# A change to a kernel

A Trainium2 kernel in raw Bass. Each change is traced through the code before it is run; then its result is given, and at the end why.

## The inputs

From the reference program:

~~~python
kernel_name = 'mk_vit_tower_d2_tok_img1024_r4_e45bf7'
~~~

The reference program's inputs, by name, type and shape:

~~~text
x: float32 [32, 3, 96, 96]
L0_tok_W_lin: float32 [256, 768]
L0_tok_b_lin: float32 [256]
L0_tok_class_token: float32 [1, 1, 256]
L0_tok_position_embeddings: float32 [1, 37, 256]
L0_attn_wq: float32 [16, 64, 256]
L0_attn_wk: float32 [16, 64, 256]
L0_attn_wv: float32 [16, 64, 256]
L0_attn_wo: float32 [256, 1024]
L0_ffn_w1: float32 [256, 1024]
L0_ffn_b1: float32 [1024]
L0_ffn_w2: float32 [1024, 256]
L0_ffn_b2: float32 [256]
L1_attn_Wq: float32 [256, 1024]
L1_attn_Wk: float32 [256, 1024]
L1_attn_Wv: float32 [256, 1024]
L1_attn_Wo: float32 [1024, 256]
L1_attn_bo: float32 [256]
L1_ffn_gate_weight: float32 [8, 256]
L1_ffn_w1: float32 [8, 1024, 256]
L1_ffn_b1: float32 [8, 1024]
L1_ffn_w2: float32 [8, 256, 1024]
L1_ffn_b2: float32 [8, 256]
~~~

## The kernel

This version passes the check below. Parts that the changes do not touch are left out, as marked.

~~~python
from contextlib import ExitStack
import concourse.bass as bass
from concourse import mybir
F32 = mybir.dt.float32
F32R = mybir.dt.float32r
BF16 = mybir.dt.bfloat16
I32 = mybir.dt.int32
ALU = mybir.AluOpType
ACT = mybir.ActivationFunctionType
AX_X = mybir.AxisListType.X
P = 128
B, C, IMG, PATCH = 32, 3, 96, 16
SIDE = IMG // PATCH
TOK = SIDE * SIDE + 1
D = 256
KD = D // P
KF = C * PATCH * PATCH // P
HEADS, DH = 16, 64
HD = HEADS * DH
KO = HD // P
FF = 1024
KH = FF // P
E = 8
TOPK = 4 * 256 * 6
NLOG = B * TOK * E
GI = 3
GW = GI * TOK + 1
NG = -(-B // GI)
NTOK = [min(GI, B - g * GI) * TOK for g in range(NG)]
T = (NG - 1) * GW + NTOK[-1]
GC = 3
CW = GC * GW
NC = -(-NG // GC)
CHUNKS = [(c * CW, min(CW, T - c * CW)) for c in range(NC)]
GROUPS = [list(range(c * GC, min((c + 1) * GC, NG))) for c in range(NC)]
QH = 4
NQ = HEADS // QH
QUADS = [(c, g, t) for c in range(NC) for g in GROUPS[c] for t in range(NQ)]
EPS = 1e-5
UNIT = 256.0
MAGIC = 1.5 * 2.0 ** 23
KNOT = 64.0
MAGIC_KNOT = MAGIC * KNOT
# ... lines 44 to 51 left out
S_B2M = S_B1M + E * KH
S_GATE = S_B2M + KD * E
S_END = S_GATE + KD * E
PIECE = KD * 1024
WSLOTS = 4
def vit_tower(nc, x, w_lin, weights, small, ident_in, mask_in, out):
    with ExitStack() as ctx:
        def sb(name, shape, dt=F32):
            return ctx.enter_context(nc.sbuf_tensor(name, shape, dt))
        def sem(name):
            return ctx.enter_context(nc.semaphore(name))
        h = sb("h", [P, KD, T])
        xn = sb("xn", [P, 2, KD, T], F32R)
        wslot = sb("wslot", [P, WSLOTS, 2, PIECE], F32R)
        raw = sb("raw", [P, 2, PIECE])
        hid = sb("hid", [P, 2, 2, KH * CW], F32R)
        work = sb("work", [P, HEADS, CW])
        vbuf = sb("vbuf", [P, 2, HD])
        probs = sb("probs", [P, 3, QH * GW])
        probsT = sb("probsT", [P, 2, QH * GW])
        xc = sb("xc", [P, 2, KD, CW])
        sq = sb("sq", [P, KD, CW])
        rs = sb("rs", [P, CW])
        rt = sb("rt", [P, CW])
        prm = sb("prm", [P, S_END])
# ... lines 77 to 79 left out
        gateR = sb("gateR", [P, 2, KD * E], F32R)
        ident = sb("ident", [P, P])
        identb = sb("identb", [P, P], BF16)
        maskf = sb("maskf", [P, 2, GW])
# ... lines 84 to 91 stand in the diff
        rsum = sb("rsum", [P, 4 * QH])
        logits = sb("logits", [P, NG * E])
        keys = sb("keys", [P, NG * E])
# ... lines 95 to 100 left out
        found = sb("found", [P, 1], I32)
        tryb = sb("tryb", [P, 1], I32)
        newb = sb("newb", [P, 1], I32)
        bank = {n: ctx.enter_context(nc.psum_tensor(n, [P, 512], F32))
                for n in ("D0", "D1", "S0", "S1", "T0", "T1", "O0", "O1")}
        BD = [bank["D0"], bank["D1"]]
        BS = [bank["S0"], bank["S1"]]
        BT = [bank["T0"], bank["T1"]]
        BO = [bank["O0"], bank["O1"]]
        BH = BD + BS
        small_in = sem("small_in")
        mats_in = sem("mats_in")
# ... lines 113 to 119 stand in the diff
        pool_line = sem("pool_line")
        consts = sem("consts")
        params = sem("params")
        masks = sem("masks")
        emb_mm = sem("emb_mm")
        h_set = sem("h_set")
        pads = sem("pads")
        ln_mean = [sem(f"ln_mean{n}") for n in range(4)]
        ln_xc = [sem(f"ln_xc{n}") for n in range(4)]
        ln_sq = [sem(f"ln_sq{n}") for n in range(4)]
        ln_var = [sem(f"ln_var{n}") for n in range(4)]
        ln_ln = [sem(f"ln_ln{n}") for n in range(4)]
        ln_rs = [sem(f"ln_rs{n}") for n in range(4)]
# ... lines 133 to 139 stand in the diff
        s_mm = [sem(f"s_mm{n}") for n in range(2)]
# ... lines 141 to 149 left out
        h_attn = [sem(f"h_attn{n}") for n in range(2)]
        ff1_mm = sem("ff1_mm")
        ff_t = sem("ff_t")
# ... lines 153 to 155 left out
        ff_knot = sem("ff_knot")
        ff_y0 = sem("ff_y0")
        ff_y1 = sem("ff_y1")
# ... lines 159 to 164 stand in the diff
        ff2_mm = sem("ff2_mm")
        ff2_ev = sem("ff2_ev")
        h_ff = sem("h_ff")
        log_mm = sem("log_mm")
# ... lines 169 to 172 left out
        gb_act = sem("gb_act")
# ... lines 174 to 177 left out
        m2_mm = sem("m2_mm")
        m_y = sem("m_y")
        h_moe = sem("h_moe")
        stored = sem("stored")
        FIRST_W = 1 + NC
        NSTART = FIRST_W + 2
        NPIECE = FIRST_W + len(weights)
        def piece_split(i):
            return (start_split, i + 1) if i < NSTART else (pool_split, i - NSTART + 1)
# ... lines 187 to 195 left out
        def place_free(i):
            if i < FIRST_W:
                return (emb_mm, KD * (i - 2)) if i >= 3 else None
            j = i - FIRST_W
            if j < WSLOTS - 1:
                return None
            return [(emb_mm, KD * NC),
                    (qk_mm[0], 16 * (NC - 1) + 8), (qk_mm[0], 16 * NC), (v_mm[0], 2 * NG), (out_mm[0], KD * NC),
                    (ff1_mm, KH * NC), (ff2_mm, KD * NC),
                    (qk_mm[1], 16 * (NC - 1) + 8), (qk_mm[1], 16 * NC), (v_mm[1], 2 * NG), (out_mm[1], KD * NC),
                    ][j - 3] if j < 14 else ((m1_mm, m2_mm)[j % 2], (KH, KD)[j % 2] * NC * ((j - 14) // 2 + 1))
        W_QKVO = [0, 6]
        W_FF, W_MOE = 4, 10
# ... lines 209 to 214 left out
        def cols(g):
            return slice(g * GW, g * GW + NTOK[g])
        def ff_bufs(s):
            w = CHUNKS[s // KH][1]
            return [work[:, 5 * (s % 3) + k, 0:w] for k in range(5)]
        def ff_pool_diff(pool, s):
# ... lines 221 to 226 stand in the diff
            nc.gpsimd.tensor_tensor(y0, y0, v, ALU.add).then_inc(ff_sum, 1)
        def moe_add(pool, e, c, dc):
            a, w = CHUNKS[c]
            j = (e * NC + c) * KD + dc
            pool.wait_ge(m_y, j + 1)
            if j >= KD * NC:
# ... lines 233 to 238 stand in the diff
            return work[:, 4 + j % 4, :]
        def moe_gate(e, c):
            return work[:, 8 + (e % 2) * NC + c, :]
        def heads_out(k, c, t, a, nt):
            m = QH * (t // 2)
# ... lines 244 to 249 stand in the diff
            sp.dma_start(prm[:, :], small).then_inc(small_in, 16)
            for i in range(NPIECE):
                if i >= 2:
                    sp.wait_ge(*piece_split(i - 2))
# ... lines 254 to 268 left out
            for c, (a, w) in enumerate(CHUNKS):
                sp.wait_ge(h_moe, KD * NC * (E - 1) + KD * (c + 1))
                sp.dma_start(out[:, :, a:a + w], h[:, :, a:a + w]).then_inc(stored, 16)
            sp.wait_ge(stored, 16 * NC)
        @block.gpsimd
# ... lines 274 to 326 stand in the diff
                        pe.wait_ge(h_set, KD * (c - 1) + dc + 1)
                    wl = [wslot[:, WSLOTS - 1, k, 0:KF * D].rearrange("p (a n) -> p a n", n=D) for k in range(2)]
                    split_products(pe, BD[dc][:, 0:w],
# ... lines 330 to 358 stand in the diff
                    a, w = CHUNKS[c]
                    pe.wait_ge(ln_out[n], c + 1)
                    for m in range(2 * KO):
                        j = 2 * KO * c + m
# ... lines 363 to 383 stand in the diff
                                       lambda i: normed(i, cols(g)),
                                       lambda i: [weight(v_w, k, HD)[:, i, half * 512:(half + 1) * 512]
                                                  for k in range(2)], KD, v_mm[l])
                def scores(q):
# ... lines 388 to 395 stand in the diff
                    pe.matmul(bank4, identb[0:nt, 0:nt], maskb[0:nt, l, :, 0:nt], start=True, stop=False,
                              skip_group_check=True)
                    r = DH * (t % 2)
                    for i, hd in enumerate(heads(t)):
                        mm = pe.matmul(BS[q % 2][0:nt, i * GW:i * GW + nt],
                                       work[r:r + DH, hd // 2, a:a + nt], work[r:r + DH, KO + hd // 2, a:a + nt],
                                       start=False, stop=(i == QH - 1), skip_group_check=True)
                    mm.then_inc(s_mm[l], 1)
                def transposes(q):
# ... lines 405 to 410 stand in the diff
                        mm = pe.transpose(BT[q % 2][0:nt, i * GW:i * GW + nt],
                                          probs[0:nt, q % 3, i * GW:i * GW + nt], ident[0:nt, 0:nt])
                    mm.then_inc(t_mm[l], 1)
# ... lines 414 to 439 left out
                for c in range(NC):
                    project_qk(c)
                    mine = [q for q in range(len(QUADS)) if QUADS[q][0] == c]
                    for q in mine + [mine[-1] + 1, mine[-1] + 2, mine[-1] + 3]:
# ... lines 444 to 448 left out
                            transposes(q - 2)
# ... lines 450 to 459 stand in the diff
                if c == 0:
                    wait_weight(pe, W_FF)
                for m in range(KH):
# ... lines 463 to 471 stand in the diff
                if c == 0:
                    wait_weight(pe, W_FF + 1)
                for dc in range(KD):
                    if c >= 1:
                        pe.wait_ge(ff2_ev, KD * (c - 1) + dc + 1)
# ... lines 477 to 497 stand in the diff
                          stop=True).then_inc(cnt_mm, 1)
            def moe_up(e, c):
                a, w = CHUNKS[c]
                if c == 0:
                    wait_weight(pe, W_MOE + 2 * e)
                for m in range(KH):
                    s = (e * NC + c) * KH + m
                    if s >= 4:
                        pe.wait_ge(m_gelu, s - 3)
# ... lines 507 to 515 stand in the diff
                    if j >= 2:
                        pe.wait_ge(gb_act, j - 1)
# ... lines 518 to 524 left out
            def moe_down(e, c):
# ... lines 526 to 530 left out
                for dc in range(KD):
                    if j >= 1:
                        pe.wait_ge(m_y, KD * (j - 1) + dc + 1)
# ... lines 534 to 544 stand in the diff
                    spread_gates(e)
                if n >= 1:
                    moe_down(*steps[n - 1])
            moe_down(*steps[-1])
        @block.scalar
        def _(act):
            done = [0]
            def link(ins):
                done[0] += 1
                ins.then_inc(act_line, 1)
                act.wait_ge(act_line, done[0])
            def high_part(i):
                act.wait_ge(raw_in[i % 2], 16 * (i // 2 + 1))
                if place_free(i):
                    act.wait_ge(*place_free(i))
                nc.scalar.activation(piece_place(i)[0], raw[:, i % 2, 0:piece_size(i)],
                                     ACT.Copy).then_inc(high_ready, 1)
            for i in range(FIRST_W):
# ... lines 563 to 592 stand in the diff
                        act.wait_ge(o_mm[l], NQ * (g - 1))
                    nc.scalar.activation(vbuf[0:NTOK[g], g % 2, 0:512], BD[0][0:NTOK[g], :],
                                         ACT.Copy).then_inc(v_act[l], 1)
# ... lines 596 to 607 left out
                def high_out(pair):
# ... lines 609 to 613 left out
                    nc.scalar.activation(heads_out(0, c, t, a, nt), out_pair(pair, nt),
# ... lines 615 to 620 stand in the diff
                            move_v(QUADS[q][1])
                        if q in mine:
# ... lines 623 to 633 stand in the diff
                if s >= 3:
                    act.wait_ge(ff_sum, s - 2)
                nc.scalar.activation(v, BH[s % 4][:, 0:CHUNKS[s // KH][1]], ACT.Identity,
                                     bias=b1u[:, s % KH:s % KH + 1], scale=UNIT).then_inc(ff_t, 1)
            def ff_shape(s):
# ... lines 639 to 644 left out
                nc.scalar.activation(v, v, ACT.Relu, scale=0.25).then_inc(ff_relu, 1)
# ... lines 646 to 663 stand in the diff
                    act.wait_ge(gb_mm, j + 1)
                    if e >= 2:
                        act.wait_ge(m_y, KD * ((e - 2) * NC + c + 1))
                    nc.scalar.activation(moe_gate(e, c)[:, 0:w], BT[j % 2][:, 0:w], ACT.Copy).then_inc(gb_act, 1)
            for s in range(E * NC * KH):
# ... lines 669 to 679 stand in the diff
            done = [0]
# ... lines 681 to 684 left out
            def link(ins):
                dve.wait_ge(dve_line, tick(ins))
# ... lines 687 to 705 left out
            def set_h(c):
                for dc in range(KD):
                    dve.wait_ge(emb_mm, KD * c + dc + 1)
                    for g in GROUPS[c]:
                        ni = NTOK[g] // TOK
                        a = g * GW - CHUNKS[c][0]
                        ins = nc.vector.tensor_tensor(
                            h[:, dc, cols(g)].rearrange("p (i n) -> p i n", n=TOK),
# ... lines 714 to 719 stand in the diff
            for c in range(NC):
# ... lines 721 to 726 stand in the diff
                for i in range(QH):
                    ins = nc.vector.tensor_copy(maskb[:, l, i, :], maskf[:, l, :])
            ins.then_inc(masks, 1)
# ... lines 730 to 766 stand in the diff
                        dve.wait_ge(o_mm[l], NQ * (g - 1))
                    nc.vector.tensor_copy(vbuf[0:NTOK[g], g % 2, 512:HD], BD[1][0:NTOK[g], :]).then_inc(v_dve[l], 1)
# ... lines 769 to 803 left out
                def add_out(c):
                    a, w = CHUNKS[c]
                    for dc in range(KD):
                        dve.wait_ge(out_mm[l], KD * c + dc + 1)
                        if l == 0:
                            ins = nc.vector.tensor_tensor(h[:, dc, a:a + w], BD[dc][:, 0:w], h[:, dc, a:a + w],
                                                          ALU.add)
                        else:
                            ins = nc.vector.scalar_tensor_tensor(
                                h[:, dc, a:a + w], BD[dc][:, 0:w], prm[:, S_BO + dc:S_BO + dc + 1],
# ... lines 814 to 820 stand in the diff
# ... lines 821 to 827 left out
# ... lines 828 to 838 stand in the diff
                dve.wait_ge(ff_t, s + 1)
                nc.vector.tensor_scalar(v, v, MAGIC, MAGIC, ALU.add, ALU.subtract).then_inc(ff_v, 1)
# ... lines 841 to 855 stand in the diff
                v, a, kn, y0, y1 = ff_bufs(s)
                c, m = s // KH, s % KH
                w = CHUNKS[c][1]
# ... lines 859 to 866 left out
            def ff_out(c):
                a, w = CHUNKS[c]
                for dc in range(KD):
                    dve.wait_ge(ff2_mm, KD * c + dc + 1)
                    t = rt[:, 0:w]
                    nc.vector.tensor_scalar(t, BO[dc][:, 0:w], b2u[:, dc:dc + 1], MAGIC, ALU.add,
                                            ALU.add).then_inc(ff2_ev, 1)
                    dve.wait_ge(ff2_ev, KD * c + dc + 1)
# ... lines 875 to 880 stand in the diff
                if s >= 1:
                    ff_interp(s - 1)
                if s < NS:
# ... lines 884 to 902 stand in the diff
                    link(nc.vector.tensor_scalar(tryb[:, :], found[:, :], 1 << bit, None, ALU.bitwise_or))
                src, than = (logits, 0.0) if i == 0 else (keys, tryb[:, 0:1].bitcast(F32))
                nc.vector.tensor_scalar(below[:, :], src[:, :], than, None, ALU.is_lt, ALU.add,
                                        accum_out=count[:, i % 2:i % 2 + 1]).then_inc(cnt_ready, 1)
                dve.wait_ge(cnt_mm, i + 1)
                total = BT[1][:, 0:1]
                if i == 0:
                    link(nc.vector.tensor_scalar(sign[:, :], total, TOPK / D, -2.0, ALU.is_ge, ALU.mult))
                    link(nc.vector.tensor_scalar(sign[:, :], sign[:, :], 1.0, None, ALU.add))
                    link(nc.vector.tensor_scalar(rank[:, :], sign[:, :], (2 * TOPK - NLOG - 1) / (2 * D),
                                                 (NLOG + 1) / (2 * D), ALU.mult, ALU.add))
                    for rows, a, b in ((NTOK[0], 0, full), (NTOK[-1], full, NG * E)):
                        link(nc.vector.tensor_scalar(keys[0:rows, a:b], logits[0:rows, a:b], sign[0:rows, 0:1],
                                                     None, ALU.mult))
                else:
                    link(nc.vector.tensor_scalar(newb[:, :], total, rank[:, 0:1], float(1 << bit), ALU.is_lt,
                                                 ALU.mult))
                    link(nc.vector.tensor_tensor(found[:, :], found[:, :], newb[:, :], ALU.bitwise_or))
            def gate():
                link(nc.vector.tensor_scalar(kth[:, :], found[:, :].bitcast(F32), sign[:, 0:1], None, ALU.mult))
                link(nc.vector.scalar_tensor_tensor(gates[0:NTOK[0], 0:full], logits[0:NTOK[0], 0:full],
                                                    kth[0:NTOK[0], 0:1], logits[0:NTOK[0], 0:full],
                                                    ALU.is_ge, ALU.mult))
                nc.vector.scalar_tensor_tensor(gates[0:NTOK[-1], full:], logits[0:NTOK[-1], full:],
                                               kth[0:NTOK[-1], 0:1], logits[0:NTOK[-1], full:],
                                               ALU.is_ge, ALU.mult).then_inc(gates_ready, 1)
            def moe_split(s):
# ... lines 930 to 933 left out
                if j >= 2:
                    dve.wait_ge(m2_mm, KD * (j - 1))
                high, low = (hid[:, j % 2, k, m * CW:m * CW + w] for k in range(2))
                nc.vector.tensor_copy(high, moe_g(s)[:, 0:w]).then_inc(m_high, 1)
# ... lines 938 to 962 stand in the diff
# ... lines 963 to 1007 left out
~~~

## The check

Each version is built for the chip and then run in the instruction-level simulator with its race detector on. The run must end, and the outputs must be finite and agree with the reference within bounds. A version can fail by a data race, a semaphore race, a deadlock, NaN or inf, wrong values, a read of memory that it has not written, or a refusal by the build. The simulator fills memory that was never written with NaN and refuses most reads of bytes that still belong to an earlier tile.

## Change 1, to the kernel above

~~~diff
--- before.py
+++ after.py
@@ -84,8 +84,8 @@
         maskb = sb("maskb", [P, 2, QH, GW], BF16)
         mean_w = sb("mean_w", [P, P])
         c_eps = sb("c_eps", [P, 1])
-        c_zero = sb("c_zero", [P, 1])
-        c_knot = sb("c_knot", [P, 1])
+        c_knot0 = sb("c_knot0", [P, 1])
+        c_knot1 = sb("c_knot1", [P, 1])
         negmax = sb("negmax", [P, 4 * QH])
         maxes = sb("maxes", [P, 4 * QH])
         sums = sb("sums", [P, 4 * QH])
@@ -113,7 +113,6 @@
         raw_in = [sem("raw_in0"), sem("raw_in1")]
         high_ready = sem("high_ready")
         start_split = sem("start_split")
-        pool_high = sem("pool_high")
         pool_split = sem("pool_split")
         dve_line = sem("dve_line")
         act_line = sem("act_line")
@@ -133,7 +132,6 @@
         ln_out = [sem(f"ln_out{n}") for n in range(4)]
         qk_mm = [sem(f"qk_mm{n}") for n in range(2)]
         qk_act = [sem(f"qk_act{n}") for n in range(2)]
-        qk_dve = [sem(f"qk_dve{n}") for n in range(2)]
         v_mm = [sem(f"v_mm{n}") for n in range(2)]
         v_act = [sem(f"v_act{n}") for n in range(2)]
         v_dve = [sem(f"v_dve{n}") for n in range(2)]
@@ -159,6 +157,7 @@
         ff_dy = sem("ff_dy")
         ff_frac = sem("ff_frac")
         ff_lin = sem("ff_lin")
+        y0_gated = sem("y0_gated")
         ff_q = sem("ff_q")
         ff_sum = sem("ff_sum")
         ff_hid = sem("ff_hid")
@@ -221,6 +220,9 @@
             v, a, kn, y0, y1 = ff_bufs(s)
             pool.wait_ge(ff_y1, s + 1)
             nc.gpsimd.tensor_tensor(y1, y1, y0, ALU.subtract).then_inc(ff_dy, 1)
+            pool.wait_ge(ff_dy, s + 1)
+            pool.wait_ge(ff_frac, s + 1)
+            nc.gpsimd.tensor_tensor(a, a, y1, ALU.mult).then_inc(ff_lin, 1)
         def ff_pool_sum(pool, s):
             v, a, kn, y0, y1 = ff_bufs(s)
             pool.wait_ge(ff_q, s + 1)
@@ -233,6 +235,17 @@
                 pool.wait_ge(h_moe, j - KD * NC + 1)
             nc.gpsimd.tensor_tensor(h[:, dc, a:a + w], h[:, dc, a:a + w], moe_y(j)[:, 0:w],
                                     ALU.add).then_inc(h_moe, 1)
+        def moe_first(pool, j):
+            c, dc = j // KD, j % KD
+            a, w = CHUNKS[c]
+            pool.wait_ge(gb_act, c + 1)
+            pool.wait_ge(m_y, j + 1)
+            y = moe_y0(j)[:, 0:w]
+            nc.gpsimd.tensor_tensor(y, y, moe_gate(0, c)[:, 0:w], ALU.mult).then_inc(y0_gated, 1)
+            pool.wait_ge(y0_gated, j + 1)
+            nc.gpsimd.tensor_tensor(h[:, dc, a:a + w], h[:, dc, a:a + w], y, ALU.add).then_inc(h_moe, 1)
+        def moe_y0(j):
+            return vbuf[:, j // 3, j % 3 * CW:(j % 3 + 1) * CW] if j < 6 else probs[:, j - 6, 0:CW]
         def moe_g(s):
             return work[:, s % 4, :]
         def moe_y(j):
@@ -244,6 +257,8 @@
             return hid[:, c % 2, k, :].rearrange("p (m n) -> p m n", n=CW)[:, m:m + QH, a:a + nt]
         def out_pair(pair, nt):
             return BO[pair % 2][:, 0:QH * GW].rearrange("p (m n) -> p m n", n=GW)[:, :, 0:nt]
+        def qk_sides(l, c):
+            return [(2 * l, 2), (2 * l, 3)] if c == 0 else [(2 * l + 1, c - 1)]
         block = ctx.enter_context(nc.Block())
         @block.sync
         def _(sp):
@@ -274,53 +289,55 @@
         def _(pool):
             nc.gpsimd.memset(mean_w[:, :], 1.0 / D).then_inc(consts, 1)
             nc.gpsimd.memset(c_eps[:, :], EPS).then_inc(consts, 1)
-            nc.gpsimd.memset(c_zero[:, :], 0.0).then_inc(consts, 1)
-            nc.gpsimd.memset(c_knot[:, :], -KNOT / UNIT).then_inc(consts, 1)
+            nc.gpsimd.memset(c_knot0[:, :], MAGIC_KNOT / UNIT).then_inc(consts, 1)
+            nc.gpsimd.memset(c_knot1[:, :], (MAGIC_KNOT - KNOT) / UNIT).then_inc(consts, 1)
             nc.gpsimd.memset(logits[:, :], BIG).then_inc(consts, 1)
             nc.gpsimd.memset(keys[:, :], BIG).then_inc(consts, 1)
             nc.gpsimd.memset(gates[:, :], 0.0).then_inc(consts, 1)
             def split(i):
-                pool.wait_ge(raw_in[i % 2], 16 * (i // 2 + 1))
-                if place_free(i):
-                    pool.wait_ge(*place_free(i))
+                pool.wait_ge(high_ready, i + 1)
                 high, low = piece_place(i)
-                nc.gpsimd.tensor_copy(high, raw[:, i % 2, :]).then_inc(pool_high, 1)
-                pool.wait_ge(pool_high, i - NSTART + 1)
                 nc.gpsimd.tensor_tensor(low, raw[:, i % 2, :], high.bitcast(F32),
                                         ALU.subtract).then_inc(pool_split, 1)
-            for i in range(NSTART, FIRST_W + 6):
+            for i in range(NSTART, FIRST_W + W_FF + 2):
                 split(i)
             for s in range(KH * NC + 1):
+                if s in (KH + 3, 2 * KH + 3):
+                    split(FIRST_W + W_FF + 2 + s // KH - 1)
                 if s >= 1:
                     ff_pool_sum(pool, s - 1)
                 if s < KH * NC:
                     ff_pool_diff(pool, s)
-            for i in range(FIRST_W + 6, FIRST_W + W_MOE + 4):
+            for i in range(FIRST_W + 8, FIRST_W + W_MOE + 4):
                 split(i)
-            for e in range(E):
+            for e in range(1, E):
                 for c in range(NC):
-                    if c == 0 and e >= 1 and e + 1 < E:
+                    if c == 0 and e + 1 < E:
                         for i in (2, 3):
                             split(FIRST_W + W_MOE + 2 * e + i)
+                    if e == 1 and c == 0:
+                        for j in range(KD * NC):
+                            moe_first(pool, j)
                     for dc in range(KD):
                         moe_add(pool, e, c, dc)
-        def split_products(pe, psum, w, xs, n, last_sem=None):
+        def split_products(pe, psum, w, xs, n, last_sem, between=None):
             k = 0
             for i in range(n):
                 (wh, wl), (xh, xl) = w(i), xs(i)
                 for a, b in ((wh, xh), (wh, xl), (wl, xh)):
                     mm = pe.matmul(psum, a, b, start=(k == 0), stop=(k == 3 * n - 1))
                     k += 1
-            if last_sem is not None:
-                mm.then_inc(last_sem, 1)
+                if between is not None and i == n // 2 - 1:
+                    between()
+            mm.then_inc(last_sem, 1)
         @block.tensor
         def _(pe):
             def hidden(slot, kk, a, w):
                 return [hid[:, slot, k, kk * CW + a:kk * CW + a + w] for k in range(2)]
             def normed(kk, sl):
                 return [xn[:, k, kk, sl] for k in range(2)]
-            pe.wait_ge(*piece_split(0))
-            for c, (a, w) in enumerate(CHUNKS):
+            def embed(c):
+                a, w = CHUNKS[c]
                 pe.wait_ge(*piece_split(1 + c))
                 for dc in range(KD):
                     if c >= 1:
@@ -330,29 +347,25 @@
                                    lambda i: [t[:, i, dc * P:(dc + 1) * P] for t in wl],
                                    lambda i: [hid[:, c % 2, k, i * w:(i + 1) * w] for k in range(2)],
                                    KF, emb_mm)
-            def layernorm(n, source, per):
-                if n == 0:
-                    pe.wait_ge(consts, 1)
-                def variance(c):
-                    a, w = CHUNKS[c]
-                    pe.wait_ge(ln_sq[n], c + 1)
-                    if c >= 2:
-                        pe.wait_ge(ln_rs[n], c - 1)
-                    for k in range(KD):
-                        mm = pe.matmul(BT[c % 2][:, 0:w], mean_w[:, :], sq[:, k, 0:w],
-                                       start=(k == 0), stop=(k == KD - 1))
-                    mm.then_inc(ln_var[n], 1)
-                for c, (a, w) in enumerate(CHUNKS):
-                    pe.wait_ge(source, per * (c + 1))
-                    if c >= 2:
-                        pe.wait_ge(ln_xc[n], c - 1)
-                    for k in range(KD):
-                        mm = pe.matmul(BS[c % 2][:, 0:w], mean_w[:, :], h[:, k, a:a + w],
-                                       start=(k == 0), stop=(k == KD - 1))
-                    mm.then_inc(ln_mean[n], 1)
-                    if c >= 1:
-                        variance(c - 1)
-                variance(NC - 1)
+            NORMED = [h_set, h_attn[0], h_ff, h_attn[1]]
+            def mean(n, c):
+                a, w = CHUNKS[c]
+                pe.wait_ge(NORMED[n], KD * (c + 1))
+                if c >= 1:
+                    pe.wait_ge(ln_xc[n], c)
+                for k in range(KD):
+                    mm = pe.matmul(BT[0][:, 0:w], mean_w[:, :], h[:, k, a:a + w],
+                                   start=(k == 0), stop=(k == KD - 1))
+                mm.then_inc(ln_mean[n], 1)
+            def variance(n, c):
+                a, w = CHUNKS[c]
+                pe.wait_ge(ln_sq[n], c + 1)
+                if c >= 1:
+                    pe.wait_ge(ln_out[n], c)
+                for k in range(KD):
+                    mm = pe.matmul(BT[1][:, 0:w], mean_w[:, :], sq[:, k, 0:w],
+                                   start=(k == 0), stop=(k == KD - 1))
+                mm.then_inc(ln_var[n], 1)
             def attention(l, n):
                 q_w, k_w, v_w, o_w = (W_QKVO[l] + i for i in range(4))
                 def project_qk(c):
@@ -363,21 +376,30 @@
                         wj = (q_w, k_w)[m // KO]
                         if c == 0 and m % KO == 0:
                             wait_weight(pe, wj)
-                        if j >= 2:
-                            pe.wait_ge((qk_act, qk_dve)[j % 2][l], j // 2)
-                        if m < 2 and c >= 1:
+                        if m >= 4:
+                            pe.wait_ge(qk_act[l], j - 3)
+                        elif m < 2 and c >= 1:
                             pe.wait_ge(h_attn[l], KD * (c - 1) + m + 1)
+                        elif m < 2 and l == 0:
+                            pe.wait_ge(h_set, KD * (NC - 1) + m + 1)
+                        elif l == 1 and c == 0:
+                            pe.wait_ge(ff_t, KH * NC - 3 + m)
                         mc = m % KO
-                        split_products(pe, BD[m % 2][:, 0:w],
+                        split_products(pe, BH[m % 4][:, 0:w],
                                        lambda i: [weight(wj, k, HD)[:, i, mc * P:(mc + 1) * P] for k in range(2)],
                                        lambda i: normed(i, slice(a, a + w)), KD, qk_mm[l])
+                        for k, side in enumerate(qk_sides(l, c)):
+                            if m == 8 * k:
+                                mean(*side)
+                            if m == 8 * k + 4:
+                                variance(*side)
                 def project_v(g):
                     if g == 0:
                         wait_weight(pe, v_w)
                     c = g // GC
                     for half in range(2):
                         if g % GC == 0:
-                            pe.wait_ge((qk_act, qk_dve)[half][l], KO * (c + 1))
+                            pe.wait_ge(qk_act[l], 2 * KO * (c + 1))
                         else:
                             pe.wait_ge((v_act, v_dve)[half][l], g)
                         split_products(pe, BD[half][0:NTOK[g], :],
@@ -388,8 +410,7 @@
                     c, g, t = QUADS[q]
                     nt, a = NTOK[g], g * GW - CHUNKS[c][0]
                     if t == 0 and g % GC == 0:
-                        pe.wait_ge(qk_act[l], KO * (c + 1))
-                        pe.wait_ge(qk_dve[l], KO * (c + 1))
+                        pe.wait_ge(qk_act[l], 2 * KO * (c + 1))
                     if q >= 2:
                         pe.wait_ge(s_exp[l], QH * (q - 1))
                     bank4 = BS[q % 2][0:nt, 0:QH * GW].rearrange("p (h n) -> p h n", h=QH)[:, :, 0:nt]
@@ -405,6 +426,8 @@
                     c, g, t = QUADS[q]
                     nt = NTOK[g]
                     pe.wait_ge(p_norm[l], q + 1)
+                    if t == 0 and g % GC == 0:
+                        pe.wait_ge(ln_out[qk_sides(l, c)[-1][0]], qk_sides(l, c)[-1][1] + 1)
                     if q >= 2:
                         pe.wait_ge(t_dve[l], q - 1)
                     for i in range(QH):
@@ -450,10 +473,18 @@
                         if q - 3 in mine:
                             values(q - 3)
                     project_out(c)
-            layernorm(0, h_set, KD)
+            pe.wait_ge(*piece_split(0))
+            embed(0)
+            embed(1)
+            pe.wait_ge(consts, 1)
+            mean(0, 0)
+            embed(2)
+            variance(0, 0)
+            mean(0, 1)
+            embed(3)
+            variance(0, 1)
             pe.wait_ge(masks, 2)
             attention(0, 0)
-            layernorm(1, h_attn[0], KD)
             def ff_up(c):
                 a, w = CHUNKS[c]
                 pe.wait_ge(ln_out[1], c + 1)
@@ -463,9 +494,17 @@
                     s = KH * c + m
                     if s >= 4:
                         pe.wait_ge(ff_t, s - 3)
+                    elif s < 2:
+                        pe.wait_ge(h_attn[0], KD * (NC - 1) + s + 1)
                     split_products(pe, BH[s % 4][:, 0:w],
                                    lambda i: [weight(W_FF, k, FF)[:, i, m * P:(m + 1) * P] for k in range(2)],
                                    lambda i: normed(i, slice(a, a + w)), KD, ff1_mm)
+                    if c == 0 and m == 0:
+                        mean(1, 3)
+                    if c == 0 and m == 4:
+                        variance(1, 3)
+                    if c >= 2 and m == 5:
+                        mean(2, c - 2)
             def ff_down(c):
                 a, w = CHUNKS[c]
                 pe.wait_ge(ff_hid, KH * (c + 1))
@@ -477,21 +516,23 @@
                     split_products(pe, BO[dc][:, 0:w],
                                    lambda i: [weight(W_FF + 1, k, D)[:, i, dc * P:(dc + 1) * P] for k in range(2)],
                                    lambda i: hidden(c % 2, i, 0, w), KH, ff2_mm)
+                    if c >= 1 and c <= 2 and dc == 0:
+                        variance(2, c - 1)
             for c in range(NC):
                 ff_up(c)
                 if c >= 1:
                     ff_down(c - 1)
             ff_down(NC - 1)
-            layernorm(2, h_ff, KD)
             attention(1, 2)
-            layernorm(3, h_attn[1], KD)
-            pe.wait_ge(params, 5)
-            for g in range(NG):
-                pe.wait_ge(ln_out[3], g // GC + 1)
-                split_products(pe, BO[0][0:NTOK[g], g * E:(g + 1) * E],
-                               lambda i: normed(i, cols(g)),
-                               lambda i: [gateR[:, k, i * E:(i + 1) * E] for k in range(2)], KD,
-                               log_mm)
+            mean(3, 3)
+            def router():
+                pe.wait_ge(params, 5)
+                for g in range(NG):
+                    pe.wait_ge(ln_out[3], g // GC + 1)
+                    split_products(pe, BO[0][0:NTOK[g], g * E:(g + 1) * E],
+                                   lambda i: normed(i, cols(g)),
+                                   lambda i: [gateR[:, k, i * E:(i + 1) * E] for k in range(2)], KD,
+                                   log_mm)
             def sum_counts(i):
                 pe.wait_ge(cnt_ready, i + 1)
                 pe.matmul(BT[1][:, 0:1], mean_w[:, :], count[:, i % 2:i % 2 + 1], start=True,
@@ -507,9 +548,10 @@
                     split_products(pe, BH[s % 4][:, 0:w],
                                    lambda i: [weight(W_MOE + 2 * e, k, FF)[:, i, m * P:(m + 1) * P] for k in range(2)],
                                    lambda i: normed(i, slice(a, a + w)), KD, m1_mm)
-                    if s < 16:
-                        sum_counts(2 * s)
-                        sum_counts(2 * s + 1)
+                    if s == 4:
+                        variance(3, 3)
+                    if m % 2 and 1 <= e * NC + c <= 4:
+                        sum_counts(8 * (e * NC + c - 1) + m // 2)
             def spread_gates(e):
                 for c, (a, w) in enumerate(CHUNKS):
                     j = e * NC + c
@@ -534,11 +576,16 @@
                     split_products(pe, BO[dc][:, 0:w],
                                    lambda i: [weight(W_MOE + 2 * e + 1, k, D)[:, i, dc * P:(dc + 1) * P]
                                               for k in range(2)],
-                                   lambda i: hidden(j % 2, i, 0, w), KH, m2_mm)
+                                   lambda i: hidden(j % 2, i, 0, w), KH, m2_mm,
+                                   between=(lambda: sum_counts(8 * j + 4 + 2 * dc)) if e == 0 else None)
+                    if e == 0:
+                        sum_counts(8 * j + 5 + 2 * dc)
             steps = [(e, c) for e in range(E) for c in range(NC)]
             for n, (e, c) in enumerate(steps):
                 moe_up(e, c)
-                if n == 1:
+                if n == 0:
+                    router()
+                if n == NC + 1:
                     pe.wait_ge(gates_ready, 1)
                     spread_gates(0)
                 if c == 1 and e >= 1:
@@ -563,30 +610,32 @@
                 high_part(i)
             act.wait_ge(consts, 7)
             act.wait_ge(small_in, 16)
-            def layernorm(n):
-                def square(c):
-                    w = CHUNKS[c][1]
-                    act.wait_ge(ln_xc[n], c + 1)
-                    if c >= 1:
-                        act.wait_ge(ln_var[n], c)
-                    nc.scalar.activation(sq[:, :, 0:w], xc[:, c % 2, :, 0:w], ACT.Square).then_inc(ln_sq[n], 1)
-                square(0)
-                for c, (a, w) in enumerate(CHUNKS):
-                    act.wait_ge(ln_var[n], c + 1)
-                    if c >= 1:
-                        act.wait_ge(ln_out[n], c)
-                    nc.scalar.activation(rt[:, 0:w], BT[c % 2][:, 0:w], ACT.Ln,
-                                         bias=c_eps[:, 0:1]).then_inc(ln_ln[n], 1)
-                    act.wait_ge(ln_ln[n], c + 1)
-                    nc.scalar.activation(rs[:, 0:w], rt[:, 0:w], ACT.Exp, scale=-0.5).then_inc(ln_rs[n], 1)
-                    if c + 1 < NC:
-                        square(c + 1)
+            def square(n, c):
+                w = CHUNKS[c][1]
+                act.wait_ge(ln_xc[n], c + 1)
+                if c >= 1:
+                    act.wait_ge(ln_var[n], c)
+                nc.scalar.activation(sq[:, :, 0:w], xc[:, c % 2, :, 0:w], ACT.Square).then_inc(ln_sq[n], 1)
+            def inv_root(n, c):
+                w = CHUNKS[c][1]
+                act.wait_ge(ln_var[n], c + 1)
+                if c >= 1:
+                    act.wait_ge(ln_out[n], c)
+                nc.scalar.activation(rt[:, 0:w], BT[1][:, 0:w], ACT.Ln,
+                                     bias=c_eps[:, 0:1]).then_inc(ln_ln[n], 1)
+                act.wait_ge(ln_ln[n], c + 1)
+                nc.scalar.activation(rs[:, 0:w], rt[:, 0:w], ACT.Exp, scale=-0.5).then_inc(ln_rs[n], 1)
             def attention(l):
                 def move_q(c):
                     w = CHUNKS[c][1]
-                    for m in range(0, 2 * KO, 2):
+                    for m in range(2 * KO):
                         act.wait_ge(qk_mm[l], 2 * KO * c + m + 1)
-                        nc.scalar.activation(work[:, m, 0:w], BD[0][:, 0:w], ACT.Copy).then_inc(qk_act[l], 1)
+                        nc.scalar.activation(work[:, m, 0:w], BH[m % 4][:, 0:w], ACT.Copy).then_inc(qk_act[l], 1)
+                        for k, side in enumerate(qk_sides(l, c)):
+                            if m == 8 * k + 2:
+                                square(*side)
+                            if m == 8 * k + 5:
+                                inv_root(*side)
                 def move_v(g):
                     act.wait_ge(v_mm[l], 2 * g + 1)
                     if g >= 2:
@@ -615,6 +664,9 @@
                                          ACT.Copy).then_inc(o_high[l], 1)
                 for c in range(NC):
                     move_q(c)
+                    if c == NC - 1:
+                        high_part(FIRST_W + W_QKVO[l] + 4)
+                        high_part(FIRST_W + W_QKVO[l] + 5)
                     mine = [q for q in range(len(QUADS)) if QUADS[q][0] == c]
                     for q in mine + [mine[-1] + 1, mine[-1] + 2, mine[-1] + 3]:
                         if q in mine and QUADS[q][2] == 0:
@@ -623,11 +675,13 @@
                             exps(q)
                         if q - 3 in mine and q % 2 == 0:
                             high_out((q - 3) // 2)
-            layernorm(0)
-            for i in range(FIRST_W, NSTART):
+            square(0, 0)
+            inv_root(0, 0)
+            square(0, 1)
+            inv_root(0, 1)
+            for i in range(FIRST_W, FIRST_W + 4):
                 high_part(i)
             attention(0)
-            layernorm(1)
             def ff_load(s):
                 v, a, kn, y0, y1 = ff_bufs(s)
                 act.wait_ge(ff1_mm, s + 1)
@@ -646,18 +700,29 @@
             def ff_knots(s):
                 v, a, kn, y0, y1 = ff_bufs(s)
                 act.wait_ge(ff_knot, s + 1)
-                nc.scalar.activation(y0, kn, ACT.Gelu, scale=-1.0 / UNIT).then_inc(ff_y0, 1)
-                nc.scalar.activation(y1, kn, ACT.Gelu, bias=c_knot[:, 0:1], scale=-1.0 / UNIT).then_inc(ff_y1, 1)
+                nc.scalar.activation(y0, kn, ACT.Gelu, bias=c_knot0[:, 0:1], scale=-1.0 / UNIT).then_inc(ff_y0, 1)
+                nc.scalar.activation(y1, kn, ACT.Gelu, bias=c_knot1[:, 0:1], scale=-1.0 / UNIT).then_inc(ff_y1, 1)
             NS = KH * NC
             ff_load(0)
+            square(1, 3)
             for s in range(NS):
                 ff_shape(s)
                 if s + 1 < NS:
                     ff_load(s + 1)
                 ff_knots(s)
-            layernorm(2)
+                if s == 3:
+                    inv_root(1, 3)
+                if s % KH == 1 and s // KH in (1, 2):
+                    high_part(FIRST_W + W_FF + 1 + s // KH)
+                if s % KH == 6 and s // KH >= 2:
+                    square(2, s // KH - 2)
+                if s % KH == 1 and s // KH == 3:
+                    inv_root(2, 0)
+            inv_root(2, 1)
+            for i in (8, 9):
+                high_part(FIRST_W + i)
             attention(1)
-            layernorm(3)
+            square(3, 3)
             def spread(e):
                 for c, (a, w) in enumerate(CHUNKS):
                     j = e * NC + c
@@ -669,11 +734,19 @@
                 e, c, m = s // (NC * KH), s // KH % NC, s % KH
                 w = CHUNKS[c][1]
                 act.wait_ge(m1_mm, s + 1)
+                if s == 6:
+                    inv_root(3, 3)
+                if s in (10, 12):
+                    high_part(FIRST_W + W_MOE + s // 2 - 3)
+                if e >= 1 and e + 1 < E and (c, m) in ((0, 1), (1, 4)):
+                    high_part(FIRST_W + W_MOE + 2 * e + 2 + c)
                 if s >= 4:
                     act.wait_ge(m_hid, s - 3)
                 nc.scalar.activation(moe_g(s)[:, 0:w], BH[s % 4][:, 0:w], ACT.Gelu_apprx_tanh,
                                      bias=prm[:, S_B1M + e * KH + m:S_B1M + e * KH + m + 1]).then_inc(m_gelu, 1)
-                if c == 1 and m == KH - 1:
+                if c == 1 and m == KH - 1 and e >= 1:
+                    if e == 1:
+                        spread(0)
                     spread(e)
         @block.vector
         def _(dve):
@@ -714,6 +787,26 @@
                             BD[dc][:, a:a + NTOK[g]].rearrange("p (i n) -> p i n", n=TOK),
                             addT[:, dc:dc + 1, :].to_broadcast([P, ni, TOK]), ALU.add)
                     ins.then_inc(h_set, 1)
+            def center(n, c):
+                a, w = CHUNKS[c]
+                dve.wait_ge(ln_mean[n], c + 1)
+                mean = BT[0][:, 0:w].rearrange("p (a n) -> p a n", a=1).to_broadcast([P, KD, w])
+                nc.vector.tensor_tensor(xc[:, c % 2, :, 0:w], h[:, :, a:a + w], mean,
+                                        ALU.subtract).then_inc(ln_xc[n], 1)
+            def finish(n, c):
+                a, w = CHUNKS[c]
+                dve.wait_ge(ln_rs[n], c + 1)
+                r, t = rs[:, 0:w], rt[:, 0:w]
+                link(nc.vector.tensor_tensor(t, r, r, ALU.mult))
+                link(nc.vector.scalar_tensor_tensor(t, BT[1][:, 0:w], EPS, t, ALU.add, ALU.mult))
+                link(nc.vector.tensor_scalar(t, t, -0.5, 1.5, ALU.mult, ALU.add))
+                link(nc.vector.tensor_tensor(r, t, r, ALU.mult))
+                x2 = xc[:, c % 2, :, 0:w]
+                rb = rs[:, 0:w].rearrange("p (a n) -> p a n", a=1).to_broadcast([P, KD, w])
+                link(nc.vector.tensor_tensor(x2, x2, rb, ALU.mult))
+                link(nc.vector.tensor_copy(xn[:, 0, :, a:a + w], x2))
+                nc.vector.tensor_tensor(xn[:, 1, :, a:a + w], x2, xn[:, 0, :, a:a + w].bitcast(F32),
+                                        ALU.subtract).then_inc(ln_out[n], 1)
             low_part(0)
             low_part(1)
             dve.wait_ge(params, 3)
@@ -721,6 +814,10 @@
                 if c + 2 < FIRST_W:
                     low_part(c + 2)
                 set_h(c)
+                if c >= 1 and c <= 2:
+                    center(0, c - 1)
+                if c >= 2:
+                    finish(0, c - 2)
             dve.wait_ge(mats_in, 32)
             nc.vector.tensor_copy(identb[:, :], ident[:, :]).then_inc(masks, 1)
             for l in range(2):
@@ -730,37 +827,7 @@
             dve.wait_ge(emb_mm, KD * NC)
             nc.vector.memset(hid[:, :, :, :].rearrange("p s k (m n) -> p (s k m) n", n=GW)[:, :, GW - 1:GW].bitcast(F32),
                              0.0).then_inc(pads, 1)
-            def layernorm(n):
-                def center(c):
-                    a, w = CHUNKS[c]
-                    dve.wait_ge(ln_mean[n], c + 1)
-                    if c >= 2:
-                        dve.wait_ge(ln_out[n], c - 1)
-                    mean = BS[c % 2][:, 0:w].rearrange("p (a n) -> p a n", a=1).to_broadcast([P, KD, w])
-                    nc.vector.tensor_tensor(xc[:, c % 2, :, 0:w], h[:, :, a:a + w], mean,
-                                            ALU.subtract).then_inc(ln_xc[n], 1)
-                center(0)
-                for c, (a, w) in enumerate(CHUNKS):
-                    if c + 1 < NC:
-                        center(c + 1)
-                    dve.wait_ge(ln_rs[n], c + 1)
-                    r, t = rs[:, 0:w], rt[:, 0:w]
-                    link(nc.vector.tensor_tensor(t, r, r, ALU.mult))
-                    link(nc.vector.scalar_tensor_tensor(t, BT[c % 2][:, 0:w], EPS, t, ALU.add, ALU.mult))
-                    link(nc.vector.tensor_scalar(t, t, -0.5, 1.5, ALU.mult, ALU.add))
-                    link(nc.vector.tensor_tensor(r, t, r, ALU.mult))
-                    x2 = xc[:, c % 2, :, 0:w]
-                    rb = rs[:, 0:w].rearrange("p (a n) -> p a n", a=1).to_broadcast([P, KD, w])
-                    link(nc.vector.tensor_tensor(x2, x2, rb, ALU.mult))
-                    link(nc.vector.tensor_copy(xn[:, 0, :, a:a + w], x2))
-                    nc.vector.tensor_tensor(xn[:, 1, :, a:a + w], x2, xn[:, 0, :, a:a + w].bitcast(F32),
-                                            ALU.subtract).then_inc(ln_out[n], 1)
             def attention(l):
-                def move_k(c):
-                    w = CHUNKS[c][1]
-                    for m in range(1, 2 * KO, 2):
-                        dve.wait_ge(qk_mm[l], 2 * KO * c + m + 1)
-                        nc.vector.tensor_copy(work[:, m, 0:w], BD[1][:, 0:w]).then_inc(qk_dve[l], 1)
                 def move_v(g):
                     dve.wait_ge(v_mm[l], 2 * g + 2)
                     if g >= 2:
@@ -814,7 +881,9 @@
                                 h[:, dc, a:a + w], ALU.add, ALU.add)
                         ins.then_inc(h_attn[l], 1)
                 for c in range(NC):
-                    move_k(c)
+                    for side in qk_sides(l, c):
+                        center(*side)
+                        finish(*side)
                     mine = [q for q in range(len(QUADS)) if QUADS[q][0] == c]
                     for q in mine + [mine[-1] + 1, mine[-1] + 2, mine[-1] + 3]:
                         if q in mine and QUADS[q][2] == 0:
@@ -828,11 +897,9 @@
                         if q - 3 in mine and q % 2 == 0:
                             low_out((q - 3) // 2)
                     add_out(c)
-            layernorm(0)
             for i in range(FIRST_W, NSTART):
                 low_part(i)
             attention(0)
-            layernorm(1)
             NS = KH * NC
             def ff_round(s):
                 v = ff_bufs(s)[0]
@@ -841,15 +908,11 @@
             def ff_find(s):
                 v, a, kn, y0, y1 = ff_bufs(s)
                 dve.wait_ge(ff_abs, s + 1)
-                link(nc.vector.tensor_scalar(a, a, 16 * KNOT, (KNOT - 1) / 2, ALU.min, ALU.subtract))
-                nc.vector.tensor_scalar(kn, a, MAGIC_KNOT, MAGIC_KNOT, ALU.add, ALU.subtract).then_inc(ff_knot, 1)
+                nc.vector.tensor_scalar(kn, a, -(KNOT - 1) / 2, MAGIC_KNOT, ALU.add, ALU.add).then_inc(ff_knot, 1)
                 dve.wait_ge(ff_knot, s + 1)
-                nc.vector.tensor_tensor(a, kn, a, ALU.subtract).then_inc(ff_frac, 1)
+                nc.vector.scalar_tensor_tensor(a, kn, MAGIC_KNOT, a, ALU.subtract, ALU.subtract).then_inc(ff_frac, 1)
             def ff_interp(s):
                 v, a, kn, y0, y1 = ff_bufs(s)
-                dve.wait_ge(ff_dy, s + 1)
-                dve.wait_ge(ff_frac, s + 1)
-                nc.vector.scalar_tensor_tensor(a, a, -(KNOT - 1) / 2, y1, ALU.add, ALU.mult).then_inc(ff_lin, 1)
                 dve.wait_ge(ff_lin, s + 1)
                 nc.vector.scalar_tensor_tensor(y0, y0, KNOT, a, ALU.mult, ALU.subtract).then_inc(ff_q, 1)
             def ff_store(s):
@@ -875,6 +938,7 @@
                     link(nc.vector.tensor_scalar(t, t, MAGIC, 1.0 / UNIT, ALU.subtract, ALU.mult))
                     nc.vector.tensor_tensor(h[:, dc, a:a + w], h[:, dc, a:a + w], t, ALU.add).then_inc(h_ff, 1)
                     dve.wait_ge(h_ff, KD * c + dc + 1)
+            center(1, 3)
             for s in range(NS + 1):
                 if s < NS:
                     ff_round(s)
@@ -884,19 +948,26 @@
                     ff_find(s)
                 if s >= 1:
                     ff_store(s - 1)
-                if s >= 2 * KH and s % KH == 2:
+                if s == 4:
+                    finish(1, 3)
+                if 2 * KH <= s < NS and s % KH == 2:
                     ff_out(s // KH - 2)
+                if 2 * KH <= s < NS and s % KH == 6:
+                    center(2, s // KH - 2)
+                if s == 3 * KH + 2:
+                    finish(2, 0)
+            finish(2, 1)
             ff_out(NC - 2)
             ff_out(NC - 1)
-            layernorm(2)
             attention(1)
-            layernorm(3)
+            center(3, 3)
             full = (NG - 1) * E
-            dve.wait_ge(log_mm, NG)
-            dve.wait_ge(consts, 7)
-            link(nc.vector.tensor_copy(logits[0:NTOK[0], 0:full], BO[0][0:NTOK[0], 0:full]))
-            link(nc.vector.tensor_copy(logits[0:NTOK[-1], full:], BO[0][0:NTOK[-1], full:NG * E]))
-            link(nc.vector.memset(found[:, :], 0))
+            def start_search():
+                dve.wait_ge(log_mm, NG)
+                dve.wait_ge(consts, 7)
+                link(nc.vector.tensor_copy(logits[0:NTOK[0], 0:full], BO[0][0:NTOK[0], 0:full]))
+                link(nc.vector.tensor_copy(logits[0:NTOK[-1], full:], BO[0][0:NTOK[-1], full:NG * E]))
+                link(nc.vector.memset(found[:, :], 0))
             def search(i):
                 if i > 0:
                     bit = 31 - i
@@ -938,25 +1009,41 @@
                 dve.wait_ge(m_high, s + 1)
                 nc.vector.tensor_tensor(low, moe_g(s)[:, 0:w], high.bitcast(F32), ALU.subtract).then_inc(m_hid, 1)
             def moe_out(e, c):
+                for dc in range(KD):
+                    moe_out1(e, c, dc)
+            def moe_out1(e, c, dc):
                 w = CHUNKS[c][1]
-                for dc in range(KD):
+                if True:
                     j = (e * NC + c) * KD + dc
                     dve.wait_ge(m2_mm, j + 1)
+                    if e == 0:
+                        nc.vector.tensor_scalar(moe_y0(j)[:, 0:w], BO[dc][:, 0:w],
+                                                prm[:, S_B2M + dc * E:S_B2M + dc * E + 1], None,
+                                                ALU.add).then_inc(m_y, 1)
+                        return
                     dve.wait_ge(gb_act, e * NC + c + 1)
-                    if j >= 4:
-                        dve.wait_ge(h_moe, j - 3)
+                    dve.wait_ge(h_moe, max(j - 3, 1))
                     nc.vector.scalar_tensor_tensor(
                         moe_y(j)[:, 0:w], BO[dc][:, 0:w], prm[:, S_B2M + dc * E + e:S_B2M + dc * E + e + 1],
                         moe_gate(e, c)[:, 0:w], ALU.add, ALU.mult).then_inc(m_y, 1)
             steps = [(e, c) for e in range(E) for c in range(NC)]
             for s in range(E * NC * KH):
-                if s < 16:
-                    search(2 * s)
-                    search(2 * s + 1)
-                if s == 15:
-                    gate()
+                n, m = s // KH, s % KH
                 moe_split(s)
-                if s % KH == 4 and s >= 2 * KH:
+                if s == 5:
+                    finish(3, 3)
+                if s == KH - 1:
+                    start_search()
+                if m % 2 and 1 <= n <= 4:
+                    search(8 * (n - 1) + m // 2)
+                if m == KH - 1 and 1 <= n <= 4:
+                    for i in range(4, 8):
+                        search(8 * (n - 1) + i)
+                        if i % 2:
+                            moe_out1(*steps[n - 1], (i - 4) // 2)
+                    if n == 4:
+                        gate()
+                if s % KH == 4 and s >= (NC + 2) * KH:
                     moe_out(*steps[s // KH - 2])
             moe_out(*steps[-2])
             moe_out(*steps[-1])
~~~

### Trace

1. The hunks in the diff's order.
- `c_zero`, `c_knot` become `c_knot0`, `c_knot1`.
- `pool_high` and `qk_dve` go; `y0_gated` is added.
- `ff_pool_diff` gains the product into `a` (`ff_lin`).
- `moe_first`, `moe_y0` (in `vbuf`, `probs`) and `qk_sides` are new.
- Pool `split` waits on `high_ready`; its calls are moved; `split_products` gains `between`.
- PE: `embed`, `mean` (BT[0]) and `variance` (BT[1]) are interleaved; `project_qk` uses four BH banks; the router and `sum_counts` move.
- ACT: `square`, `inv_root` and `high_part` are spread out; `move_q` takes all m; `spread(0)` is delayed.
- DVE: `center` and `finish` are spread out; `move_k` is gone; FF loses its clamp; the search moves to steps 1 to 4.

2. Sizes: TOK=37, GW=112, NG=11, CW=336, NC=4, T=1194, chunk widths 336, 336, 336, 186. FIRST_W=5 and NSTART=7. `consts` still gets seven memsets, so `consts, 7` holds, and both knot constants are written before ACT reads them.

3. Do the ACT `high_part` calls run in piece order, so that `high_ready` i+1 names piece i? Relative to FIRST_W: 0 to 3, then 4, 5 in attention 0, 6 at s=9, 7 at s=17, then 8, 9, then 10, 11 in attention 1, 12, 13 at s=10, 12, then 14, 15 at e=1, up to 24, 25 at e=6. Pool takes 2 to 5, 6 at s=11, 7 at s=19, 8 to 13, then pairs. Both orders ascend. The low write inherits `place_free` through `high_ready`, and SP refills `raw` only after `piece_split(i - 2)`.

4. Startup. PE runs embed(0), embed(1), mean(0,0), embed(2), variance(0,0), mean(0,1), embed(3), variance(0,1). DVE does center(0,0) at c=1, then at c=2 set_h(2), center(0,1), finish(0,0). Embed(2) needs h_set 3, 4 and piece 3, both issued before center(0,1). Embed(3) needs `low_part(4)` at c=2, ahead of center(0,1). variance(0,1) waits `ln_out` 1 from finish(0,0). No cycle.

5. `project_qk` banks. For m≥4, bank m%4 was last read by ACT copy j-4, covered by `qk_act >= j-3`. For l=0, c=0 the BD banks wait h_set 7, 8. For l=1, c=0, `ff_t` 29 to 32 matches FF steps 28 to 31. For c≥1, BD waits `h_attn`, and the BS readers precede the `p_norm` values PE already met.

6. Sides in attention 0, chunk 0: PE mean(0,2) after m=0, ACT square after copy 2, PE variance after m=4, ACT inv_root after copy 5, DVE center and finish. The second side does the same at 8, 10, 12, 13. Each wait looks to an earlier issue. First transposes of a chunk wait `ln_out` of its last side, so BT is free. finish(1,0) overwrites xn chunk 0 only after h_attn 2, hence after its projections.

7. Does a later layernorm spoil `sq`, `xc` or `rs`? `square(n,0)` follows `inv_root(n-1,3)` on ACT, which waited `ln_var` 4. `xc` slots alternate, and PE waits for the `ln_out` of the finish that last used a slot before it issues the mean whose `ln_mean` the next center into it waits for. `rs` before inv_root(1,0) or (3,0) is covered through the transposes' `ln_out` 4.

8. `rt` is shared by inv_root(2,0) on ACT at s=25 and ff_out(1) on DVE at s=26. Can they overlap? DVE at s=26 first runs `ff_find(26)`, waiting `ff_abs` 27, made by ACT's `ff_shape(26)`, issued after inv_root(2,0). The Trainium skill gives ScalarE a strict FIFO queue, so Exp has read `rt` before. inv_root(2,1) waits `ln_out` 1, from finish(2,0) after ff_out(1); ff_out(2) follows finish(2,1). Ordered both ways.

9. FF numbers. MAGIC_KNOT=805306368 has ulp 64, so kn is MAGIC_KNOT+64k. The biases 3145728 and 3145727.75 are exact fp32, and the Trainium skill describes scale and bias as one fused multiply-add. The Gelu arguments equal the old ones. The fraction is `(kn - MAGIC_KNOT) - a`, the old value after its -31.5 step. The clamp only mattered beyond 4, where Gelu of the negative is about 1e-4 or less; error is small. Pool's product waits `ff_dy` and `ff_frac`; DVE waits `ff_lin`; pool's sum waits `ff_q`. No loop.

10. FF sides: h_ff 2 comes at DVE s=18, PE mean(2,0) after its s=21, center at DVE s=22, square at ACT s=22, variance(2,0) in ff_down(1), inv_root at ACT s=25, finish at s=26. The second runs mean at s=29, center and square at 30, variance(2,1) in ff_down(2). finish(2,1) precedes ff_out(2), while ff_down(2) needs only `ff2_ev` 3, 4 from ff_out(1). It closes.

11. MoE without the early router wait: `moe_up(0,0)` has no `ln_out` wait printed. The transposes of attention 1 waited `ln_out[3]` 1, 2, 3, and the router waits 4 after step 0. variance(3,3) runs at PE s=4, inv_root at ACT s=6, finish at DVE s=5, start_search at s=7. ACT s=6 needs m1_mm 7 and PE s=6 needs m_gelu 3, so all proceed.

12. Search: steps 1 to 4 give 8(n-1)+0..3 at odd m, then 4, 5, out dc 0, 6, 7, out dc 1. PE puts 4 between and 5 after dc 0, then 6, 7. `m2_mm` is incremented before count 5. Down at j≥1 needs m_y 2(j-1)+dc+1, already given. Counts sit in BT[1], the open group in BO. Router logits in BO[0] are copied before `cnt_ready` 1, ahead of moe_down.

13. `moe_y0`: 3·336=1008 ≤ 1024 in `vbuf`, 336 ≤ 448 in `probs`; DVE writes before pool reads via `m_y`. Pool's split of 15 needs ACT at s=44, whose m2_mm 8 comes at PE step 4. gb_act comes at s=47, and moe_out(1,0) at DVE s=52 needs h_moe 5. No cycle. SP's last h_moe count is 8+56=64.

14. Gate slots 8 to 11: for their reuse spread(2) waits only `m_y`, yet pool reads gate 0. Is that a race? ACT at s=79 has waited m_hid 76, so DVE passed moe_out(1,2) at s=68, which waited h_moe 10. All eight moe_first steps are complete by then.

15. The riskiest new accesses are `rt` at s=25/26, closed by `dve.wait_ge(ff_abs, s + 1)`, and the gate overwrite, closed by `dve.wait_ge(h_moe, max(j - 3, 1))`. Left-out lines remain unjudged. The forecast is a pass, with residual risk in the unclamped FF value and long wait chains.

Verdict before the run: it passes the check (chance of passing: 85 in 100).

### Result

The version passed the check.

## Why change 1 passed

A near version deadlocked:

~~~text
DeadlockException: Deadlock detected!
simulate(): machine quiescent with 40 timeline(s) still parked — deadlock:
  core 0 I-13004: parked on SemWait { wait: SyncWait { sync_type: semaphore, id: 201, ant_name: Some("m_gelu"), wait_mode: sem_ge_imm, wait_value: Some(37), wait_reg: None }, receive_overhead_ns: 11 }
  core 0 I-384: parked on SemWait { wait: SyncWait { sync_type: semaphore, id: 104, ant_name: Some("high_ready"), wait_mode: sem_ge_imm, wait_value: Some(21), wait_reg: None }, receive_overhead_ns: 35 }
[cut]
~~~

From that version to this one:

~~~diff
--- before.py
+++ after.py
@@ -739,6 +739,6 @@
                 if s in (10, 12):
                     high_part(FIRST_W + W_MOE + s // 2 - 3)
-                if e >= 1 and e + 1 < E and c == 0 and m in (1, 4):
-                    high_part(FIRST_W + W_MOE + 2 * e + 2 + m // 4)
+                if e >= 1 and e + 1 < E and (c, m) in ((0, 1), (1, 4)):
+                    high_part(FIRST_W + W_MOE + 2 * e + 2 + c)
                 if s >= 4:
                     act.wait_ge(m_hid, s - 3)
~~~

The fragile spot is ACT's conversion of the second expert-ahead piece. At e=1 it is piece 20, and `place_free(20)` is `m2_mm` 8, the end of `moe_down(0, 3)`. PE issues that after `moe_up(1, 0)`, steps s=32 to 39.

In the near version ACT meets this wait at s=36 (c=0, m=4), before Gelu 36, so `m_gelu` stays at 36. After PE's step 37, `sum_counts(26)` waits `cnt_ready` 27. DVE's `search(26)` follows `moe_split(37)`, which cannot be reached while DVE waits for Gelu 36. Thus `m2_mm` 8 never comes.

The message fits: `m_gelu` 37 is likely DVE at `moe_split(36)`, whose wait line is left out. `high_ready` 21 is Pool's `pool.wait_ge(high_ready, i + 1)` for i=20.

The line `(c, m) in ((0, 1), (1, 4))` moves that wait to s=44. By then 44 Gelus are issued. DVE's searches 28 to 31, run after `moe_split(39)`, need no later Gelu than 39, so `moe_down(0, 3)` finishes. The rule comes from the code: ACT's in-order stream must not wait on work that needs its own later Gelu.

On a chip. No chip run of this version is shown, and a pass in the simulator leaves that open.

The trace in hindsight. The forecast was right. Step 13 decided it: "Pool's split of 15 needs ACT at s=44, whose m2_mm 8 comes at PE step 4". It named the right wait. It did not show that PE's step 4, including counts 24 to 31, needs nothing from ACT past s=39; the last step named `rt` and the gate slots as riskiest instead. Step 9 rests on left-out lines of `ff_shape` for the scale of `a`. The pass settles the doubts about the removed clamp and the long wait chains, within the check's bounds and its inputs.

To carry over. When a prefetch wait is moved into an engine's compute loop, find the increment it needs and follow every engine on the way to it, small count matmuls included, to confirm none needs a result that the waiting engine issues later.
